# A change to a kernel

A Trainium2 kernel in raw Bass. Each change is traced through the code before it is run; then its result is given, and at the end why.

## The inputs

From the reference program:

~~~python
kernel_name = 'mk_adaln_d2_jaxref_r8_cc6af1'
~~~

The reference program's inputs, by name, type and shape:

~~~text
L0_attn_x: float32 [16, 256, 128]
L0_attn_Wq: float32 [128, 128]
L0_attn_Wk: float32 [128, 64]
L0_attn_Wv: float32 [128, 64]
L0_attn_Wo: float32 [128, 128]
L0_attn_head_scales: float32 [8]
L0_attn_head_dirs: float32 [8, 3]
L0_ffn_ln1_w: float32 [128]
L0_ffn_ln2_w: float32 [128]
L0_ffn_Wq: float32 [128, 128]
L0_ffn_Wk: float32 [128, 32]
L0_ffn_Wv: float32 [128, 32]
L0_ffn_Wo: float32 [128, 128]
L0_ffn_Wr: float32 [128, 8]
L0_ffn_Wg: float32 [8, 128, 256]
L0_ffn_Wu: float32 [8, 128, 256]
L0_ffn_Wd: float32 [8, 256, 128]
L0_c: float32 [16, 128]
L0_wmod: float32 [128, 768]
L1_attn_Wq: float32 [128, 128]
L1_attn_Wk: float32 [128, 128]
L1_attn_Wv: float32 [128, 128]
L1_attn_Wo: float32 [128, 128]
L1_ffn_Wr: float32 [128, 8]
L1_ffn_W1: float32 [8, 128, 512]
L1_ffn_W2: float32 [8, 512, 128]
L1_c: float32 [16, 128]
L1_wmod: float32 [128, 768]
~~~

## The kernel

This version passes the check below. Parts that the changes do not touch are left out, as marked.

~~~python
from contextlib import ExitStack
import numpy as np
import concourse.bass as bass
from concourse import mybir
ALU = mybir.AluOpType
ACT = mybir.ActivationFunctionType
F32 = mybir.dt.float32
F32R = mybir.dt.float32r
BF16 = mybir.dt.bfloat16
I32 = mybir.dt.int32
AX_X = mybir.AxisListType.X
P = 128
D = 128
S = 256
NB = 16
# ... lines 16 to 21 stand in the diff
E0, F0 = 8, 256
E1, F1 = 8, 512
CAP = TOKENS // E1
RING = 4
class Attn:
    def __init__(self, index, layer, mod, heads, kv, causal, window, scale):
        self.index = index
        self.layer = layer
        self.mod = mod
        self.parts = (1, 3, 4)[index]
        self.gates = ((0,), (2,), (0, 3))[index]
        self.heads = heads
        self.hd = D // heads
        self.kv = kv
        self.causal = causal
        self.window = window
# ... lines 38 to 42 left out
        self.pairs = heads // 2
        self.first = NB * index
    def q_cols(self):
        return 384 if self.causal else 512
# ... lines 47 to 51 left out
GROUPS = 4
HEADS_BEFORE = [0, NB * 8, NB * 24]
# ... lines 54 to 63 left out
def square_constants():
    a = np.arange(P)
    row, col = a[:, None], a[None, :]
    causal = np.where(col > row, MASKED, 0.0)
    window = np.where((col < 4) | (col >= row + 1), 0.0, MASKED)
    return np.stack([np.eye(P), causal, window, causal.T, window.T, row < col, np.ones((P, P))], 1).astype(np.float32)
def select_constants():
    out = np.zeros((P, 3, 4, GROUPS, P), np.float32)
    for c in CFGS:
        for g in range(GROUPS):
            for j in range(c.per_group):
                head = g * c.per_group + j
                kv = head // (c.heads // c.kv)
                for d in range(c.hd):
                    for slot, (qp, kp) in enumerate(((0, 0), (0, 1), (1, 0))):
# ... lines 79 to 82 left out
def max_place_constant():
    out = np.zeros((P, 2, GROUPS, P), np.float32)
    for c in CFGS[0:2]:
        for h in range(c.heads):
# ... lines 87 to 105 left out
def adaln_two_layers(nc, a, out):
    with ExitStack() as ctx:
        def sb(name, shape, dt=F32):
            return ctx.enter_context(nc.sbuf_tensor(name, shape, dt))
        def psum(name, shape, dt=F32):
            return ctx.enter_context(nc.psum_tensor(name, shape, dt))
        def sem(name):
            return ctx.enter_context(nc.semaphore(name))
        ps_max = psum("ps_max", [P, 2, 512])
# ... lines 115 to 118 left out
        work = (ps_work[:], ps_four[:, 3, :])
        x_all = sb("x_all", [P, NB * BLK, D])
        res_all = sb("res_all", [P, NB * BLK, D])
        res_words = res_all[:].rearrange("p a d -> p (a d)")
        squares = res_words[:, 0:7 * P].rearrange("p (n m) -> p n m", n=7)
# ... lines 124 to 130 stand in the diff
        max_place = sb("max_place", [P, 2, GROUPS, P], F32R)
        strips = sb("strips", [P, 2, 1 + 4 * 17])
        mod_t = sb("mod_t", [P, 2, 2, NB])
        expert_c = sb("expert_c", [P, 6, 8])
        half_neg = sb("half_neg", [P, 2])
        eps = sb("eps", [P, 2])
        one = sb("one", [P, 1])
# ... lines 138 to 157 left out
        mod = sb("mod", [P, RING, 4, D])
# ... lines 159 to 171 left out
        rope_a, rope_b = rope_ab[:, 0], rope_ab[:, 1]
        split = sb("split", [P, 2, 2, S], F32R)
        q_st = sb("q_st", [P, RING, GROUPS, S], F32R)
        k_st = sb("k_st", [P, RING, GROUPS, S], F32R)
# ... lines 176 to 182 stand in the diff
        o_strips = attn_f32[:, 2]
        recip = sb("recip", [P, 2, BLK * 16])
        o_both = sb("o_both", [P, 2, 2, S])
        o_tok = o_both[:, 0].rearrange("p a (k d) -> p a k d", d=D)
# ... lines 187 to 200 left out
        rt = mod[:].rearrange("p r a d -> p (r a d)").rearrange("p (n k e) -> p n k e", n=8, e=8)
# ... lines 202 to 231 left out
        pro_dve = sem("pro_dve")
# ... lines 233 to 262 left out
        k_mm = sem("k_mm")
        k_rope = sem("k_rope")
        k_sum = sem("k_sum")
        k_lo = sem("k_lo")
        v_mm = sem("v_mm")
# ... lines 268 to 276 stand in the diff
        exp_mm = sem("exp_mm")
        exp_done = sem("exp_done")
        values_mm = sem("values_mm")
        strips_out = sem("strips_out")
        combined = sem("combined")
# ... lines 282 to 332 left out
        X = a["L0_attn_x"].rearrange("b (k p) d -> p (b k) d", p=P)
        OUT = out.rearrange("b (k p) d -> p (b k) d", p=P)
        place_stage = res_words[:, 11 * P:11 * P + 2 * GROUPS * P]
        first_loads = [
            (ident, a["squares"][:, 0, :]), (c_rows[:, 0, :], a["L0_c"]), (c_rows[:, 1, :], a["L1_c"]),
# ... lines 338 to 342 left out
            (rope[:], a["rope"]), (strips[:], a["strips"]), (squares, a["squares"]),
# ... lines 344 to 356 left out
        ]
        def n_of(c, b):
            return b + c.first
        PREP = ["stat", "mod", "xhat", "sq", "hn", "ht", "q", "k", "qd", "v", "sel0", "sel1", "sel2", "sel3"]
        POST = ["combine", "ot", "y"]
# ... lines 362 to 368 stand in the diff
        def prep_names(c):
            return [n for n in PREP if n in order(c)]
        def post_names(c):
            return [n for n in order(c) if n in POST + ROUTE]
        NO_PE = ["stat", "xhat", "sq", "hn", "rstat", "rmul"]
# ... lines 374 to 377 left out
        def slots(c, with_post, with_prep, with_next):
            names = order(c)
            early = 3 * c.heads // 4
            table = [([], [], []) for _ in range(c.heads)]
            if with_next:
                for h in range(c.heads):
# ... lines 384 to 389 stand in the diff
        def opening(c):
            names = prep_names(c)
            return [(name, range(j * c.heads // len(names), (j + 1) * c.heads // len(names)))
                    for j, name in enumerate(names)]
# ... lines 394 to 401 left out
        def at_least(eng, semaphore, value):
            if not isinstance(value, int) or value > 0:
                eng.wait_ge(semaphore, value)
        def n_of(c, b):
            return b + c.first
        def pairs_until(c, b):
            if isinstance(b, int) and b < 0:
# ... lines 409 to 419 left out
        def heads_until(c, b):
            if isinstance(b, int) and b < 0:
                return HEADS_BEFORE[c.index]
            return (b + 1) * c.heads + HEADS_BEFORE[c.index]
# ... lines 424 to 426 left out
        def flags(b):
            if not isinstance(b, int):
# ... lines 429 to 465 left out
        def pool_moe(pool):
            def chunk(t, s):
                pool.wait_ge(moe_gated, t + 1)
                xs = x_all[:, bass.ds(t * 4, 4), :]
                nc.gpsimd.tensor_tensor(xs, xs, moe_y[:, s], ALU.add).then_inc(moe_done, 1)
# ... lines 471 to 521 left out
        def dve_prologue(dve):
            nc.vector.memset(dir_rows[:], 0.0).then_inc(pro_dve, 1)
            dve.wait_ge(loads, 16 * len(first_loads))
            dve.wait_ge(pro_dve, 1)
            nc.vector.tensor_tensor(dir_rows[:, 0, :].rearrange("p (h e) -> p h e", e=16)[:, :, 0:3],
                                    ident[0:8, 0:8].unsqueeze(2).to_broadcast([8, 8, 3]),
                                    dirs[:, 0:3].unsqueeze(1).to_broadcast([8, 8, 3]), ALU.mult).then_inc(pro_dve, 1)
            dve.wait_ge(pro_dve, 2)
            nc.vector.tensor_scalar(dir_rows[:, 1, :], dir_rows[:, 0, :], dirs[:, 3:4], None,
                                    ALU.mult).then_inc(pro_dve, 1)
            dve.wait_ge(pro_act, 1)
            e = rt[:, 0, 0:2 * NB // 8, :].rearrange("p a b -> p (a b)")
            nc.vector.tensor_scalar(e, e, 1.0, None, ALU.add).then_inc(pro_dve, 1)
            dve.wait_ge(pro_dve, 4)
            nc.vector.reciprocal(e, e).then_inc(pro_dve, 1)
            dve.wait_ge(pro_dve, 5)
            nc.vector.tensor_tensor(silu_c[:].rearrange("p l b -> p (l b)"), ps_work[:, 0:2 * NB], e,
                                    ALU.mult).then_inc(pro_dve, 1)
            dve.wait_ge(pro_dve, 6)
            dve.wait_ge(pro_pe, 2)
            nc.vector.scalar_tensor_tensor(dir_mix[:], ident, 0.25, ps_work[:, P:2 * P], ALU.mult,
                                           ALU.add).then_inc(pro_dve, 1)
            dve.wait_ge(pro_pe, 3)
            both = ps_work[:, 0:4 * NB].rearrange("p (l k b) -> p l k b", l=2, k=2)
# ... lines 546 to 551 stand in the diff
            def link(ins):
                chain[0] += 1
                ins.then_inc(rt_chain, 1)
                dve.wait_ge(rt_chain, chain[0])
            shape = [P, NB * BLK, 8]
# ... lines 557 to 559 left out
            def first_of(prob, best, hot):
                link(nc.vector.tensor_reduce(best, prob, AX_X, ALU.max))
                link(nc.vector.tensor_tensor(rt[:, 3], prob, wide(best), ALU.is_equal))
                link(nc.vector.tensor_tensor(rt[:, 3], rt[:, 3], index_down, ALU.mult))
                link(nc.vector.tensor_reduce(rt1[:, 5, :], rt[:, 3], AX_X, ALU.max))
                link(nc.vector.tensor_tensor(hot, rt[:, 3], wide(rt1[:, 5, :]), ALU.is_equal))
            dve.wait_ge(rt_logit, (layer + 1) * NB)
            link(nc.vector.tensor_reduce(rt1[:, 0, :], logits[:], AX_X, ALU.max))
            nc.vector.tensor_tensor(rt[:, 0], logits[:], wide(rt1[:, 0, :]), ALU.subtract).then_inc(rt_diff, 1)
            dve.wait_ge(rt_exp, layer + 1)
            link(nc.vector.tensor_reduce(rt1[:, 1, :], rt[:, 1], AX_X, ALU.add))
# ... lines 571 to 573 left out
            if layer == 0:
                link(nc.vector.scalar_tensor_tensor(rt[:, 4], rt[:, 2], -2.0, rt[:, 1], ALU.mult, ALU.add))
                first_of(rt[:, 4], rt1[:, 4, :], rt[:, 5])
                link(nc.vector.tensor_tensor(rt[:, 2], rt[:, 2], rt[:, 5], ALU.add))
                link(nc.vector.tensor_tensor(rt[:, 2], rt[:, 2], rt[:, 1], ALU.mult))
                link(nc.vector.tensor_reduce(rt1[:, 6, :], rt[:, 2], AX_X, ALU.add))
# ... lines 580 to 585 left out
            earlier = ps_max[:, 0, 0:n * 8].rearrange("p (k e) -> p k e", e=8)
            counts = ps_max[:, 1, 0:n * 8].rearrange("p (k e) -> p k e", e=8)
            link(nc.vector.tensor_copy(rt[:, 3], counts))
            src, dst = 3, 4
            shift = 1
            while shift < n:
                link(nc.vector.tensor_copy(rt[:, dst, 0:shift], rt[:, src, 0:shift]))
                link(nc.vector.tensor_tensor(rt[:, dst, shift:], rt[:, src, shift:], rt[:, src, 0:n - shift], ALU.add))
                src, dst = dst, src
                shift *= 2
            link(nc.vector.tensor_tensor(rt[:, src], rt[:, src], counts, ALU.subtract))
            link(nc.vector.tensor_tensor(rt[:, src], rt[:, src], earlier, ALU.add))
            link(nc.vector.tensor_tensor(rt[:, src], rt[:, src], rt[:, 2], ALU.mult))
            link(nc.vector.tensor_reduce(rt1[:, 6, :], rt[:, src], AX_X, ALU.add))
            link(nc.vector.tensor_tensor(rt[:, 5], rt[:, 2], expert_c[:, 1:2, :].to_broadcast(shape), ALU.mult))
            link(nc.vector.tensor_reduce(rt1[:, 7, :], rt[:, 5], AX_X, ALU.add))
            token = expert_c[:, 2:6, :].rearrange("p a b -> p (a b)")
            link(nc.vector.tensor_scalar(rt1[:, 8, :], rt1[:, 6, :], float(CAP), None, ALU.is_lt))
            link(nc.vector.tensor_tensor(rt1[:, 7, :], rt1[:, 7, :], rt1[:, 6, :], ALU.add))
            link(nc.vector.tensor_tensor(rt1[:, 9, :], rt1[:, 7, :], token, ALU.subtract))
            link(nc.vector.tensor_tensor(rt1[:, 9, :], rt1[:, 9, :], rt1[:, 8, :], ALU.mult))
            link(nc.vector.tensor_tensor(slot_put[:], rt1[:, 9, :], token, ALU.add))
            link(nc.vector.tensor_tensor(slot_get[:], rt1[:, 7, :], rt1[:, 8, :], ALU.mult))
            nc.vector.tensor_tensor(rt1[:, 3, :], rt1[:, 3, :], rt1[:, 8, :], ALU.mult).then_inc(routed, 1)
        def dve_moe(dve):
            dve_route(dve, 0)
            def chunk(t, s):
                last = t * 2 * E0
                def unit(u):
                    n = t * 2 * E0 + u
                    dve.wait_ge(tanh_done, n + 1)
                    nc.vector.scalar_tensor_tensor(gated[:, u % 2, :], tanh_g[:, u % 2, :], 1.0,
                                                   ps_four[:, 2 * (u % 2), :], ALU.add, ALU.mult).then_inc(gated_done, 1)
# ... lines 619 to 622 left out
                def accumulate(e):
# ... lines 624 to 629 left out
                    for k in range(4):
                        y = ps_max[:, e % 2, k * D:(k + 1) * D]
                        if e == 0:
                            ins = nc.vector.tensor_scalar(acc[:, k, :], y, weight_t[:, k, e:e + 1], None, ALU.mult)
                        else:
                            ins = nc.vector.scalar_tensor_tensor(acc[:, k, :], y, weight_t[:, k, e:e + 1],
                                                                 acc[:, k, :], ALU.mult, ALU.add)
                    ins.then_inc(acc_done, 1)
# ... lines 638 to 647 left out
                nc.vector.tensor_tensor(moe_y[:, s], acc[:], res_all[:, bass.ds(t * 4, 4), :], ALU.add
# ... lines 649 to 653 left out
                for k in range(2):
                    ins = nc.vector.tensor_tensor(moe_y[:, s, 2 * k:2 * k + 2, :], moe_y[:, s, 2 * k:2 * k + 2, :],
                                                  gates_all[:, bass.ds(t * 2 + k, 1), :].to_broadcast([P, BLK, D]),
                                                  ALU.mult)
                ins.then_inc(moe_gated, 1)
# ... lines 659 to 663 left out
        def dve_route1(dve):
            dve_route(dve, 1)
            def expert(e, s):
                dve.wait_ge(ffn_mm, e + 1)
                if not isinstance(e, int) or e >= 2:
                    dve.wait_ge(ffn_store[s], 8 * (e - s))
                nc.vector.tensor_copy(y_rows[:, s].rearrange("p k d -> p (k d)"), ps_max[:, s, :]).then_inc(ffn_out, 1)
# ... lines 671 to 676 left out
            for b in range(NB):
# ... lines 678 to 684 left out
                nc.vector.tensor_tensor(xs, xs, y_all[:, b * BLK:(b + 1) * BLK, :], ALU.add).then_inc(final_done, 1)
        def pe_prologue(pe):
# ... lines 687 to 691 left out
            pe.wait_ge(pro_dve, 6)
            nc.tensor.matmul(ps_work[:, P:2 * P], dir_rows[:, 0, :], dir_rows[:, 1, :], start=True, stop=True
                             ).then_inc(pro_pe, 1)
            pe.wait_ge(pro_dve, 7)
            for layer in range(2):
                for k in range(2):
                    last = nc.tensor.matmul(ps_work[:, (2 * layer + k) * NB:(2 * layer + k + 1) * NB],
# ... lines 699 to 705 stand in the diff
            def chunk(t):
                x_t = ht_all[:, bass.ds(t * 512, 512)]
                def up(u):
                    n = t * 2 * E0 + u
                    e, f = u // 2, u % 2
                    at_least(pe, act_done, n - 1)
                    for i, w in enumerate((wg, wu)):
# ... lines 713 to 715 left out
                def down(u):
# ... lines 717 to 721 left out
                    for k in range(4):
                        last = nc.tensor.matmul(ps_max[:, e % 2, k * D:(k + 1) * D], act_t[:, f, k * P:(k + 1) * P],
                                                wd[:, e, f, :], start=(f == 0 and k == 0), stop=(f == 1),
                                                skip_group_check=True)
# ... lines 726 to 734 left out
        def pe_route1(pe):
            pe.wait_ge(rt_onehot, 1)
            pe.wait_ge(max_done, HEADS_BEFORE[2] + NB * CFGS[2].heads)
            hot = one_hot[:].rearrange("p k e -> p (k e)")
            n = NB * BLK * 8
            nc.tensor.matmul(ps_max[:, 0, 0:n], upper_ones[:, 0, :], hot, start=True, stop=True)
            nc.tensor.matmul(ps_max[:, 1, 0:n], upper_ones[:, 1, :], hot, start=True, stop=True).then_inc(rt_rank_mm, 1)
            def expert(e, s):
# ... lines 743 to 754 left out
                for k in range(4):
                    for f in range(F1 // P):
                        last = nc.tensor.matmul(ps_max[:, s, k * D:(k + 1) * D], hid_t[:, s, f, k * P:(k + 1) * P],
# ... lines 758 to 766 left out
        def _(sp):
# ... lines 768 to 770 left out
            for dst, src in first_loads[0:5]:
                sp.dma_start(dst, src).then_inc(loads, 16)
            sp.dma_start(x_all[:, 0:k, :], X[:, 0:k, :]).then_inc(x_first, 16)
            for dst, src in first_loads[5:]:
                sp.dma_start(dst, src).then_inc(loads, 16)
# ... lines 776 to 778 left out
            for dst, src in late_loads:
                sp.dma_start(dst, src).then_inc(loads_late, 16)
# ... lines 781 to 791 left out
        def _(pool):
            def ones_column(c):
                if c.index > 0:
                    pool.wait_ge(values_mm, HEADS_BEFORE[c.index])
                v = v_all[:, 0:RING * BLK * c.kv * (c.hd + 1)].rearrange("p (n e) -> p n e", e=c.hd + 1)
                nc.gpsimd.memset(v[:, :, c.hd:c.hd + 1], 1.0).then_inc(ones_ready, 1)
            nc.gpsimd.memset(zeros, 0.0).then_inc(zeros_ready, 1)
            nc.gpsimd.memset(half_neg[:], -0.5)
            nc.gpsimd.memset(eps[:], LN_EPS)
            nc.gpsimd.memset(one[:], 1.0)
            ones_column(CFGS[0])
# ... lines 803 to 809 stand in the diff
                    src = w[:, 0, :].rearrange("p (h e) -> p h e", e=c.hd)
                    dst = w[:, 1, :].rearrange("p (h e) -> p h e", e=c.hd)
                    if c.layer == 0:
                        nc.gpsimd.tensor_copy(dst[:, :, 0:half], src[:, :, half:])
                        last = nc.gpsimd.tensor_copy(dst[:, :, half:], src[:, :, 0:half])
                    else:
                        nc.gpsimd.tensor_copy(dst[:, :, 0:half], src[:, :, 1::2])
                        last = nc.gpsimd.tensor_copy(dst[:, :, half:], src[:, :, 0::2])
# ... lines 818 to 820 left out
            def prep(c, b, r, name):
                n, r2 = n_of(c, b), r % 2
                if name == "stat":
                    pool.wait_ge(mv_done, n + 1)
                    nc.gpsimd.tensor_tensor(var_eps[:, r2, :], mean_var[:, r2, :, 1], eps[:], ALU.add
# ... lines 826 to 829 left out
                if name == "mod" and c.index > 0:
                    pool.wait_ge(mod_out, n + 1)
                    scale = mod[:, r, c.index, :]
                    nc.gpsimd.tensor_tensor(scale, scale, one[:].to_broadcast([P, D]), ALU.add).then_inc(mod_scale, 1)
                if c.index == 1:
                    if name == "xhat":
                        pool.wait_ge(h_mul, n - NB + 1)
                        nc.gpsimd.tensor_tensor(h_tok[:, r], h_tok[:, r],
                                                mod[:, r, 0:1, :].to_broadcast([P, BLK, D]), ALU.add
                                                ).then_inc(h_done, 1)
                    if name == "sq":
                        pool.wait_ge(ssq_done, n - NB + 1)
                        nc.gpsimd.tensor_tensor(ssq_eps[:, r2, :], ssq[:, r2, :], eps[:], ALU.add
# ... lines 843 to 846 left out
                if name in ("q", "k"):
# ... lines 848 to 853 left out
                    if c.index > 0 or i == 1:
                        nc.gpsimd.tensor_tensor(split[0:m, i, 0, :], rope_a[0:m, i, :], rope_b[0:m, i, :], ALU.add)
                        nc.gpsimd.tensor_tensor(rope_a[0:m, i, :], rope_a[0:m, i, :], rope_b[0:m, i, :],
                                                ALU.add).then_inc(sum_done, 1)
# ... lines 858 to 860 left out
                    else:
                        nc.gpsimd.tensor_tensor(rope_a[0:m, i, :], rope_a[0:m, i, :], rope_b[0:m, i, :],
                                                ALU.add).then_inc(sum_done, 1)
            def post(c, b, r, name):
                if name == "y" and c.index != 1:
                    pool.wait_ge(y_out, n_of(c, b) + 1)
                    xs = x_all[:, bass.ds(b * BLK, BLK), :]
                    nc.gpsimd.tensor_tensor(xs, xs, y_tok[:, r % 2], ALU.add).then_inc(x_done, 1)
                if name == "rstat":
                    m, r2 = routed_before(c, b), r % 2
                    if c.index == 1:
                        pool.wait_ge(rt_ssq, b + 1)
                        nc.gpsimd.tensor_tensor(var_eps_rt[:, r2, :], ssq_rt[:, r2, :], eps[:], ALU.add
                                                ).then_inc(rt_var, 1)
                    else:
                        pool.wait_ge(rt_mv, b + 1)
                        nc.gpsimd.tensor_tensor(var_eps_rt[:, r2, :], mean_var_rt[:, r2, :, 1], var_eps_rt[:, r2, :],
                                                ALU.add).then_inc(rt_var, 1)
# ... lines 879 to 881 left out
                if name == "rmul" and c.index == 2:
                    pool.wait_ge(rt_mul, routed_before(c, b) + 1)
                    nc.gpsimd.tensor_tensor(hn_rt[:, r % 2], hn_rt[:, r % 2],
                                            mod[:, r, 1:2, :].to_broadcast([P, BLK, D]), ALU.add).then_inc(rt_h, 1)
            def maxima(c, b, r, name):
                pass
            def start(c):
# ... lines 889 to 893 left out
                if c.index == 0:
                    pool.wait_ge(loads_late, 16 * len(late_loads))
                    nc.gpsimd.tensor_copy(upper_ones[:], squares[:, 5:7, :]).then_inc(ones_ready, 1)
# ... lines 897 to 910 left out
        def _(act):
            act_prologue(act)
            def load_select(c):
                at_least(act, sel_mm, 4 * c.first)
                act.wait_ge(sel_load, 16 * (c.index + 1))
                nc.scalar.copy(select[:].rearrange("p b g m -> p (b g m)"), stage).then_inc(select_ready, 1)
            def prep(c, b, r, name):
                n, r2 = n_of(c, b), r % 2
                if name == "mod":
# ... lines 920 to 923 left out
                    nc.scalar.copy(mod[:, r, 0:c.parts, :].rearrange("p a d -> p (a d)"),
                                   work[bank_of(c, name)][:, 0:c.parts * D]).then_inc(mod_out, 1)
                if name == "sq":
# ... lines 927 to 932 left out
                if name == "ht":
# ... lines 934 to 950 left out
                if name[:3] == "sel":
# ... lines 952 to 956 left out
                    src = work[bank_of(c, name)].rearrange("p (g s) -> p g s", g=2)
                    if j < 2:
                        nc.scalar.copy(dst, src).then_inc(sel_out, 1)
# ... lines 960 to 962 left out
            def post(c, b, r, name):
# ... lines 964 to 976 left out
                if name == "rht":
                    act.wait_ge(rt_ht_mm, m + 1)
                    src = work[bank_of(c, name)][:, 0:S]
# ... lines 980 to 983 left out
                    else:
                        nc.scalar.copy(ht_rt[:, r2, :], src).then_inc(rt_ht_out, 1)
# ... lines 986 to 991 left out
            def maxima(c, b, r, name):
# ... lines 993 to 997 left out
                nc.scalar.copy(max_t[0:c.heads, r2, :], work[bank_of(c, name)][0:c.heads, 0:S]).then_inc(mt_hi, 1)
# ... lines 999 to 1008 left out
            def pair_out(c, b, p):
                base = 32 * (p % 4)
                act.wait_ge(values_mm, HEADS_BEFORE[c.index] + b * c.heads + 2 * p + 2)
# ... lines 1012 to 1015 left out
            def segment(c, b, r):
                w = c.q_cols()
                for h, (_, before, behind) in enumerate(slots(c, *flags(b))):
                    walk(c, b, r, post, prep, maxima, before)
                    hn = HEADS_BEFORE[c.index] + b * c.heads + h
                    act.wait_ge(exp_mm, hn + 1)
# ... lines 1022 to 1039 left out
        def _(dve):
            dve_prologue(dve)
            def prep(c, b, r, name):
                n, r2 = n_of(c, b), r % 2
                if name == "stat":
                    if c.index == 0:
                        if isinstance(b, int) and b < 2:
# ... lines 1047 to 1063 left out
                if name == "mod":
                    dve.wait_ge(mod_out, n + 1)
                    for g, part in enumerate(c.gates):
                        gate = mod[:, r, part, :]
# ... lines 1068 to 1071 left out
                    for g, part in enumerate(c.gates):
# ... lines 1073 to 1076 left out
                    if c.index > 0 and isinstance(b, int) and b == 0:
                        dve.wait_ge(select_ready, c.index + 1)
                    for g, part in enumerate(c.gates):
                        dst = block_of(gates_all, b) if part >= 2 else mod[:, r, part, :]
                        last = nc.vector.tensor_tensor(dst, gate_tmp[:, g, 0, :], gate_tmp[:, g, 1, :], ALU.mult)
                    last.then_inc(gate_done, 1)
                if name == "xhat":
# ... lines 1084 to 1089 left out
                    if c.index == 1:
                        dve.wait_ge(xhat_done, n + 1)
                        dve.wait_ge(mod_scale, n - NB + 1)
                        nc.vector.tensor_tensor(h_tok[:, r], h_tok[:, r],
                                                mod[:, r, 1:2, :].to_broadcast([P, BLK, D]), ALU.mult
                                                ).then_inc(h_mul, 1)
                if name == "hn":
# ... lines 1097 to 1116 left out
            def post(c, b, r, name):
                n, r2 = n_of(c, b), r % 2
                if name == "combine":
                    dve.wait_ge(combined, n + 1)
                    at_least(dve, ot_mm, n)
                    rows = BLK * c.heads
                    po = work[bank_of(c, name)][:, 0:rows * (c.hd + 1)].rearrange("p (h e) -> p h e", e=c.hd + 1)
                    nc.vector.reciprocal(recip[:, r2, 0:rows], po[:, :, c.hd]).then_inc(recip_done, 1)
                    dve.wait_ge(recip_done, n + 1)
                    nc.vector.tensor_tensor(o_tok[:, r2].rearrange("p k (h e) -> p (k h) e", e=c.hd),
                                            po[:, :, 0:c.hd],
                                            recip[:, r2, 0:rows].unsqueeze(2).to_broadcast([P, rows, c.hd]),
                                            ALU.mult).then_inc(o_done, 1)
                if name == "y":
                    dve.wait_ge(y_mm, n + 1)
                    y = work[bank_of(c, name)][:, 0:S].rearrange("p (k d) -> p k d", k=BLK)
                    if c.index != 1:
                        if isinstance(b, int):
                            at_least(dve, x_done, NB * (c.index == 2) + b)
                        nc.vector.tensor_tensor(y_tok[:, r2], y, mod[:, r, 0:1, :].to_broadcast([P, BLK, D]),
                                                ALU.mult).then_inc(y_out, 1)
                    else:
                        nc.vector.tensor_tensor(y_tok[:, r2], y, h_tok[:, r], ALU.add).then_inc(y_out, 1)
# ... lines 1140 to 1155 left out
                if name == "rmul":
# ... lines 1157 to 1162 left out
                    else:
# ... lines 1164 to 1168 left out
                        dve.wait_ge(rt_xhat, b + 1)
                        dve.wait_ge(mod_scale, NB + b + 1)
                        nc.vector.tensor_tensor(hn_rt[:, r2], hn_rt[:, r2], mod[:, r, 2:3, :].to_broadcast([P, BLK, D]),
                                                ALU.mult).then_inc(rt_mul, 1)
# ... lines 1173 to 1188 stand in the diff
                    dve.wait_ge(mt_hi, n + 1)
                    nc.vector.tensor_tensor(max_t[32:32 + c.heads, r2, :], work[bank_of(c, name)][0:c.heads, 0:S],
                                            max_t[0:c.heads, r2, :].bitcast(F32), ALU.subtract).then_inc(mt_out, 1)
                else:
                    j = int(name[5])
                    dve.wait_ge(place_mm, 2 * n + j + 1)
                    half = q_st[:, r, 2 * j:2 * j + 2, :]
# ... lines 1196 to 1201 stand in the diff
                    prep(c, 1, 1, name)
                    for h in heads:
                        head_max(c, 0, 0, h)
                for name in MAXIMA:
                    maxima(c, 0, 0, name)
            def segment(c, b, r):
                for h, (max_heads, before, behind) in enumerate(slots(c, *flags(b))):
# ... lines 1209 to 1221 left out
        def _(pe):
            pe_prologue(pe)
            def prep(c, b, r, name, free):
                n, r2 = n_of(c, b), r % 2
                m = c.kv * c.hd
                bank = work[bank_of(c, name)]
                at_least(pe, *free)
                if name == "mod":
                    pe.wait_ge(c_bcast_done, n + 1)
                    nc.tensor.matmul(bank[:, 0:c.parts * D], c_bcast[:, r2, :],
                                     wmod[:, c.layer, c.mod:c.mod + c.parts * D],
                                     start=True, stop=True).then_inc(mod_mm, 1)
                if name == "ht":
                    if c.index == 1:
                        pe.wait_ge(hn_done, n - NB + 1)
                        src = hn_tok[:, r2]
                    else:
                        pe.wait_ge(xhat_done, n + 1)
                        src = h_tok[:, r]
                    for k in range(BLK):
                        last = nc.tensor.transpose(bank[:, k * P:(k + 1) * P], src[:, k, :], ident)
                    last.then_inc(ht_mm, 1)
                if name == "q":
                    pe.wait_ge(ht_out, n + 1)
                    for i in range(2):
                        last = nc.tensor.matmul(bank[:, i * S:(i + 1) * S], wq[:, c.index, i, :], h_t[:, r2, :],
                                                start=True, stop=True)
                    last.then_inc(q_mm, 1)
                if name == "k":
                    for i in range(2):
                        last = nc.tensor.matmul(bank[0:m, i * S:(i + 1) * S], wk[c.index][:, i, :],
                                                h_t[:, r2, :], start=True, stop=True)
                    last.then_inc(k_mm, 1)
                if name == "qd":
                    pe.wait_ge(q_sum, n + 1)
                    nc.tensor.matmul(bank[:, 0:S], dir_mix[:], rope_a[:, 0, :], start=True, stop=True
                                     ).then_inc(qd_mm, 1)
                if name == "v":
                    for k in range(BLK):
                        last = nc.tensor.matmul(bank[:, k * P:k * P + m], h_t[:, r2, k * P:(k + 1) * P],
                                                wv[c.index], start=True, stop=True)
                    last.then_inc(v_mm, 1)
                if name[:3] == "sel":
                    j = int(name[3])
                    i, rows = j // 2, (P, m)[j // 2]
                    if j % 2 == 0:
                        pe.wait_ge((q_lo, k_lo)[i], n + 1)
                    for g in range(2):
                        for part in range(2):
                            last = nc.tensor.matmul(bank[:, g * S:(g + 1) * S],
                                                    select[0:rows, 2 * i + part, 2 * (j % 2) + g, :],
                                                    split[0:rows, i, part, :], start=(part == 0), stop=(part == 1))
                    last.then_inc(sel_mm, 1)
            def post(c, b, r, name, free):
                n, r2 = n_of(c, b), r % 2
                bank = work[bank_of(c, name)]
                pe.wait_ge(*free)
                if name == "combine":
                    pe.wait_ge(strips_out, pairs_until(c, b))
                    w = 4 * (c.hd + 1)
                    columns = bank[:, 0:BLK * c.heads * (c.hd + 1)].rearrange(
                        "p (k g j i e) -> p k g i j e", k=BLK, g=c.pairs // 4, i=2, e=c.hd + 1)
                    for k in range(BLK):
                        for g in range(c.pairs // 4):
                            for i in range(2):
                                at = i * S + k * P
                                last = nc.tensor.matmul(columns[:, k, g, i], o_strips[:, g, at:at + P],
                                                        strips[:, c.kind, 1:1 + w], start=True, stop=True)
                    last.then_inc(combined, 1)
                if name == "ot":
                    pe.wait_ge(o_done, n + 1)
                    for k in range(BLK):
                        last = nc.tensor.transpose(bank[:, k * P:(k + 1) * P], o_tok[:, r2, k, :], ident)
                    last.then_inc(ot_mm, 1)
                if name == "y":
                    pe.wait_ge(ot_out, n + 1)
                    for k in range(BLK):
                        last = nc.tensor.matmul(bank[:, k * P:(k + 1) * P], o_t[:, r2, k * P:(k + 1) * P],
                                                wo[:, c.index, :], start=True, stop=True)
                    last.then_inc(y_mm, 1)
                if name == "rht":
# ... lines 1303 to 1306 left out
                    for k in range(BLK):
                        last = nc.tensor.transpose(bank[:, k * P:(k + 1) * P], hn_rt[:, r2, k, :], ident)
                    last.then_inc(rt_ht_mm, 1)
                if name == "rlog":
                    pe.wait_ge(rt_ht_out, routed_before(c, b) + 1)
                    for k in range(BLK):
                        last = nc.tensor.matmul(bank[:, k * 8:(k + 1) * 8], ht_rt[:, r2, k * P:(k + 1) * P],
                                                wr[:, c.layer, :], start=True, stop=True)
                    last.then_inc(rt_logit_mm, 1)
            def max_scores(c, b, r, h):
                n = n_of(c, b)
                hn = HEADS_BEFORE[c.index] + b * c.heads + h
                g, base = h // c.per_group, (h % c.per_group) * c.strip
                rows = slice(base, base + c.krows)
                if h == 0:
                    pe.wait_ge(sel_out, 4 * n + 4)
# ... lines 1323 to 1339 stand in the diff
                                                k_st[rows, r, g, :], start=True, stop=True)
                    last.then_inc(max_mm, 1)
            def exp_scores(c, b, r, h):
                n = n_of(c, b)
                hn = HEADS_BEFORE[c.index] + b * c.heads + h
                g, base = h // c.per_group, (h % c.per_group) * c.strip
                rows = slice(base, base + c.krows + 2)
                if h == 0:
                    pe.wait_ge(place_done, 2 * n + 2)
                if h >= 3:
                    pe.wait_ge(exp_done, hn - 2)
                elif isinstance(b, int) and b == 0:
                    at_least(pe, exp_done, HEADS_BEFORE[c.index])
                else:
                    at_least(pe, exp_done, hn + 1 - (h + c.heads - max(k for k in range(c.heads) if k % 3 == h)))
                bank = ps_exp[:, h % 3, :]
# ... lines 1356 to 1367 stand in the diff
                last = nc.tensor.matmul(bank[:, S:S + w], k_st[rows, r, g, P:S], q_st[rows, r, g, second],
                                        start=False, stop=True, skip_group_check=True)
                last.then_inc(exp_mm, 1)
            def values(c, b, r, h):
                hn = HEADS_BEFORE[c.index] + b * c.heads + h
                pe.wait_ge(exp_done, hn + 1)
# ... lines 1374 to 1377 left out
                kv = h // (c.heads // c.kv)
                for kb in range(BLK):
                    first = P if c.causal and kb == 1 else 0
                    last = nc.tensor.matmul(ps_out[0:c.hd + 1, (h % 2) * S + first:(h % 2 + 1) * S],
                                            v_tok[c.index][:, r, kb, kv, :],
                                            probs[:, h % 4, kb * S:kb * S + S - first],
                                            start=(kb == 0), stop=(kb == 1), skip_group_check=True)
                last.then_inc(values_mm, 1)
            def maxima(c, b, r, name, free):
                n, r2 = n_of(c, b), r % 2
# ... lines 1388 to 1397 stand in the diff
                    last.then_inc(mt_mm, 1)
                else:
                    j = int(name[5])
                    pe.wait_ge(mt_out, n + 1)
                    for g in range(2):
                        last = nc.tensor.matmul(bank[:, g * S:(g + 1) * S], max_place[:, c.kind, 2 * j + g, :],
                                                max_t[:, r2, :], start=True, stop=True)
                    last.then_inc(place_mm, 1)
            readers = {"mod": (mod_out, 1, 1), "ht": (ht_out, 1, 1), "q": (q_rope, 1, 1), "k": (k_rope, 1, 1),
                       "v": (v_out, 1, 1), "combine": (o_done, 1, 1), "ot": (ot_out, 1, 1), "y": (y_out, 1, 1),
                       "rows": (mt_out, 1, 1), "place0": (place_done, 2, 1), "place1": (place_done, 2, 2)}
# ... lines 1409 to 1427 left out
            def start(c):
                if c.index == 2:
                    free = {0: (rt_logit, NB), 1: (act_done, TOKENS // 512 * 2 * E0)}
                else:
                    free = {0: (y_out, c.first), 1: (o_done, c.first)}
# ... lines 1433 to 1440 left out
                for name, heads in opening(c):
                    prep_step(c, 1, 1, name)
                    for h in heads:
# ... lines 1444 to 1446 left out
            def segment(c, b, r):
# ... lines 1448 to 1450 left out
                for h, (max_heads, before, behind) in enumerate(slots(c, *flags(b))):
# ... lines 1452 to 1457 left out
                    elif flags(b)[0]:
                        values(c, b - 1, (r - 1) % RING, c.heads - 2 + h)
                    walk(c, b, r, *steps, behind)
            def finish(c):
                for h in (c.heads - 2, c.heads - 1):
# ... lines 1463 to 1472 left out
_SHAPES = {"squares": square_constants, "rope": rope_tables, "experts": expert_constants,
# ... lines 1474 to 1494 left out
~~~

## The check

Each version is built for the chip and then run in the instruction-level simulator with its race detector on. The run must end, and the outputs must be finite and agree with the reference within bounds. A version can fail by a data race, a semaphore race, a deadlock, NaN or inf, wrong values, a read of memory that it has not written, or a refusal by the build. The simulator fills memory that was never written with NaN and refuses most reads of bytes that still belong to an earlier tile.

## Change 1, to the kernel above

~~~diff
--- before.py
+++ after.py
@@ -16,6 +16,7 @@
 BLK = S // P
 TOKENS = NB * S
 LN_EPS = 1e-5
+LEAST = -3e38
 MASKED = -1e30
 CLIP = 100.0
 RSQRT_D = float(D) ** -0.5
@@ -124,7 +125,7 @@
         ident_sb = sb("ident", [P, P])
         ident = ident_sb[:]
         ident_bf = sb("ident_bf", [P, P], BF16)
-        masks = sb("masks", [P, 4, P], BF16)
+        masks = sb("masks", [P, 2, P], BF16)
         upper_ones = sb("upper_ones", [P, 2, P], BF16)
         rope = sb("rope", [P, 4, S])
         select = sb("select", [P, 4, GROUPS, P], F32R)
@@ -176,7 +177,9 @@
         v_all = sb("v_all", [P, RING * BLK * 16 * 9])
         v_tok = [v_all[:, 0:RING * BLK * c.kv * (c.hd + 1)].rearrange(
             "p (r k h e) -> p r k h e", r=RING, k=BLK, h=c.kv) for c in CFGS]
-        row_max = sb("row_max", [P, 2, 3, 16])
+        row_max = sb("row_max", [P, 2, BLK, 16])
+        wait_cell = sb("wait_cell", [P, 6])
+        q_masks = sb("q_masks", [P, 3, P])
         max_t = sb("max_t", [P, 2, S], F32R)
         attn_f32 = sb("attn_f32", [P, 4, 2, 512])
         probs = attn_f32[:, 0:2].rearrange("p a b c -> p (a b) c")
@@ -268,9 +271,9 @@
         v_out = sem("v_out")
         sel_mm = sem("sel_mm")
         sel_out = sem("sel_out")
+        window_open = sem("window_open")
         max_mm = sem("max_mm")
         max_done = sem("max_done")
-        max_all = sem("max_all")
         mt_mm = sem("mt_mm")
         mt_hi = sem("mt_hi")
         mt_out = sem("mt_out")
@@ -362,7 +365,7 @@
         MAXIMA = ["rows", "place0", "place1"]
         ROUTE = ["rstat", "rmul", "rht", "rlog"]
         def order(c):
-            return (["stat", "mod", "combine", "xhat", "ot"] + (["sq", "y", "hn", "ht"] if c.index == 1 else ["ht", "y"])
+            return (["stat", "combine", "mod", "xhat", "ot"] + (["sq", "y", "hn", "ht"] if c.index == 1 else ["ht", "y"])
                     + (["q", "k", "qd", "v", "sel0", "sel1", "sel2", "rows", "sel3"] if c.index == 0 else
                        ["q", "k", "rstat", "v", "sel0", "rmul", "sel1", "sel2", "rht", "sel3", "rows", "rlog"])
                     + ["place0", "place1"])
@@ -384,6 +387,8 @@
                     table[h * early // c.heads][0].append(h)
             for j, name in enumerate(names):
                 at = 2 + j * (2 * c.heads - 2) // len(names)
+                if name == "combine":
+                    at = max(at, 3)
                 if (name in POST + ROUTE and with_post) or (name in PREP and with_prep) or (name in MAXIMA and with_next):
                     table[at // 2][1 + at % 2].append(name)
             return table
@@ -546,6 +551,10 @@
             nc.vector.tensor_copy(mod_t[:, :, 0, :], both[:, :, 0, :])
             nc.vector.tensor_scalar(mod_t[:, :, 1, :], both[:, :, 1, :], 1.0, None, ALU.add).then_inc(pro_dve, 1)
             nc.vector.memset(o_strips, 0.0)
+            nc.vector.tensor_copy(q_masks[:, 0, :], squares[:, 1, :])
+            nc.vector.tensor_copy(q_masks[:, 1, :], squares[:, 2, :])
+            nc.vector.tensor_copy(q_masks[:, 2, :], squares[:, 1, :]).then_inc(pro_dve, 1)
+            dve.wait_ge(pro_dve, 9)
             nc.vector.tensor_copy(max_place[:].rearrange("p k g m -> p (k g m)"), place_stage).then_inc(pro_dve, 1)
         chain = [0]
         def dve_route(dve, layer):
@@ -699,7 +708,7 @@
                                             wmod[:, layer, k * D:(k + 1) * D], silu_c[:, layer, :],
                                             start=True, stop=True)
             last.then_inc(pro_pe, 1)
-            pe.wait_ge(pro_dve, 9)
+            pe.wait_ge(pro_dve, 10)
             pe.wait_ge(ones_ready, 2)
         def pe_moe(pe):
             pe.wait_ge(rt_logit, NB)
@@ -803,7 +812,7 @@
             nc.gpsimd.memset(max_t[:].bitcast(F32), 0.0).then_inc(ones_ready, 1)
             pool.wait_ge(loads, 16 * len(first_loads))
             nc.gpsimd.tensor_copy(ident_bf[:], squares[:, 0, :])
-            nc.gpsimd.tensor_copy(masks[:], squares[:, 1:5, :])
+            nc.gpsimd.tensor_copy(masks[:], squares[:, 3:5, :])
             def rotate(c):
                 for w in (wq[:, c.index], wk[c.index]):
                     half = c.hd // 2
@@ -1173,16 +1182,23 @@
             def head_max(c, b, r, h):
                 n, r2 = n_of(c, b), r % 2
                 hn = HEADS_BEFORE[c.index] + b * c.heads + h
-                parts = 3 if c.causal else 2
                 dve.wait_ge(max_mm, hn + 1)
+                if c.causal:
+                    nc.vector.tensor_copy(wait_cell[:, h % 4:h % 4 + 1], one[:])
                 if h == 0:
                     at_least(dve, mt_mm, n - 1)
-                src = ps_max[:, h % 2, 0:c.q_cols()].rearrange("p (k s) -> p k s", k=parts)
-                nc.vector.tensor_reduce(row_max[:, r2, 0:parts, h], src, AX_X, ALU.max).then_inc(max_done, 1)
-                if h == c.heads - 1 and c.causal:
-                    dve.wait_ge(max_done, hn + 1)
-                    nc.vector.tensor_tensor(row_max[:, r2, 1, 0:c.heads], row_max[:, r2, 1, 0:c.heads],
-                                            row_max[:, r2, 2, 0:c.heads], ALU.max).then_inc(max_all, 1)
+                    if c.causal and not isinstance(n, int):
+                        nc.vector.tensor_copy(wait_cell[:, 4 + r2:5 + r2], one[:])
+                if c.causal:
+                    for k, (first, last) in enumerate(((0, P), (P, 3 * P))):
+                        ins = nc.vector.tensor_tensor_reduce(
+                            ps_max[:, h % 2, first:last], ps_max[:, h % 2, first:last],
+                            q_masks[:].rearrange("p n m -> p (n m)")[:, first:last], 1.0, LEAST, ALU.add, ALU.max,
+                            row_max[:, r2, k, h:h + 1])
+                    ins.then_inc(max_done, 1)
+                else:
+                    src = ps_max[:, h % 2, 0:c.q_cols()].rearrange("p (k s) -> p k s", k=BLK)
+                    nc.vector.tensor_reduce(row_max[:, r2, :, h], src, AX_X, ALU.max).then_inc(max_done, 1)
             def maxima(c, b, r, name):
                 n, r2 = n_of(c, b), r % 2
                 if name == "rows":
@@ -1196,6 +1212,9 @@
                     nc.vector.tensor_tensor(half, half.bitcast(F32), work[bank_of(c, name)].rearrange("p (g s) -> p g s", g=2),
                                             ALU.add).then_inc(place_done, 1)
             def start(c):
+                if c.index == 1:
+                    nc.vector.memset(q_masks[:, 1, :], 0.0).then_inc(window_open, 1)
+                    dve.wait_ge(window_open, 1)
                 for name in prep_names(c):
                     prep(c, 0, 0, name)
                 for name, heads in opening(c):
@@ -1323,17 +1342,9 @@
                 at_least(pe, max_done, hn - 1)
                 bank = ps_max[:, h % 2, :]
                 if c.causal:
-                    nc.tensor.matmul(bank[:, 0:P], ident_bf[:], masks[:, 0, :], start=True, stop=False,
-                                     skip_group_check=True)
-                    nc.tensor.matmul(bank[:, 2 * P:3 * P], ident_bf[:], masks[:, 0, :], start=False, stop=False,
-                                     skip_group_check=True)
-                    if c.window:
-                        nc.tensor.matmul(bank[:, P:2 * P], ident_bf[:], masks[:, 1, :], start=False, stop=False,
-                                         skip_group_check=True)
-                    nc.tensor.matmul(bank[:, 0:P], q_st[rows, r, g, 0:P], k_st[rows, r, g, 0:P], start=False,
-                                     stop=True, skip_group_check=True)
-                    nc.tensor.matmul(bank[:, P:3 * P], q_st[rows, r, g, P:S], k_st[rows, r, g, :], start=False,
-                                     stop=True, skip_group_check=True).then_inc(max_mm, 1)
+                    nc.tensor.matmul(bank[:, 0:P], q_st[rows, r, g, 0:P], k_st[rows, r, g, 0:P], start=True, stop=True)
+                    nc.tensor.matmul(bank[:, P:3 * P], q_st[rows, r, g, P:S], k_st[rows, r, g, :], start=True,
+                                     stop=True).then_inc(max_mm, 1)
                 else:
                     for k in range(BLK):
                         last = nc.tensor.matmul(bank[:, k * S:(k + 1) * S], q_st[rows, r, g, k * P:(k + 1) * P],
@@ -1356,12 +1367,12 @@
                 second = slice(P, S) if c.causal else slice(0, S)
                 w = second.stop - second.start
                 if c.causal:
-                    nc.tensor.matmul(bank[:, 0:P], ident_bf[:], masks[:, 2, :], start=True, stop=False,
+                    nc.tensor.matmul(bank[:, 0:P], ident_bf[:], masks[:, 0, :], start=True, stop=False,
                                      skip_group_check=True)
-                    nc.tensor.matmul(bank[:, S:S + P], ident_bf[:], masks[:, 2, :], start=False, stop=False,
+                    nc.tensor.matmul(bank[:, S:S + P], ident_bf[:], masks[:, 0, :], start=False, stop=False,
                                      skip_group_check=True)
                     if c.window:
-                        nc.tensor.matmul(bank[:, P:S], ident_bf[:], masks[:, 3, :], start=False, stop=False,
+                        nc.tensor.matmul(bank[:, P:S], ident_bf[:], masks[:, 1, :], start=False, stop=False,
                                          skip_group_check=True)
                 nc.tensor.matmul(bank[:, 0:S], k_st[rows, r, g, 0:P], q_st[rows, r, g, :], start=not c.causal,
                                  stop=True, skip_group_check=True)
@@ -1388,10 +1399,7 @@
                 bank = work[bank_of(c, name)]
                 pe.wait_ge(*free)
                 if name == "rows":
-                    if c.causal:
-                        pe.wait_ge(max_all, n + 1)
-                    else:
-                        pe.wait_ge(max_done, HEADS_BEFORE[c.index] + (b + 1) * c.heads)
+                    pe.wait_ge(max_done, HEADS_BEFORE[c.index] + (b + 1) * c.heads)
                     for k in range(BLK):
                         last = nc.tensor.transpose(bank[0:c.heads, k * P:(k + 1) * P],
                                                    row_max[:, r2, k, 0:c.heads], ident)
~~~

### Trace

1. The diff, in order:
- `LEAST = -3e38` is new. `masks` shrinks from [P,4,P] to [P,2,P] BF16.
- `row_max` goes from [P,2,3,16] to [P,2,2,16]. `wait_cell` [P,6] and `q_masks` [P,3,P] fp32 are new.
- Semaphore `window_open` replaces `max_all`.
- `order` puts `combine` before `mod`; `slots` forces combine to `at >= 3`.
- `dve_prologue` gains three copies, one increment and a wait on 9; PE now waits for `pro_dve` 10.
- Pool fills `masks` from `squares[:, 3:5]`.
- `head_max` uses `tensor_tensor_reduce` in place on `ps_max`, plus `wait_cell` copies.
- DVE `start` for index 1 clears `q_masks[:, 1]`.
- `max_scores` loses its mask matmuls; `exp_scores` uses masks 0 and 1; `rows` waits on `max_done` only.

2. Space. `masks` frees 512 bytes and `row_max` frees 128. `q_masks` adds 1536 and `wait_cell` 24 before padding. Net growth is about 0.9 KiB per partition. The total cannot be formed from the printed lines. One semaphore replaces another.

3. Mask contents. `squares` is stacked as eye, causal, window, causal.T, window.T, row<col, ones. Slice 3:5 is causal.T and window.T, which `exp_scores` formerly read as masks 2 and 3 and now reads as 0 and 1. The same bytes are added. `q_masks` flat is causal at 0:128, window at 128:256, causal at 256:384. The removed matmuls put causal at bank columns 0:P and 2P:3P and window at P:2P. The layouts agree.

4. Is the window slice right for every causal config? The old code added it only under `c.window`. The new code always adds `q_masks[:, 1]`, zeroed at `if c.index == 1`. This fits a windowed config 0 and an open config 1. The CFGS lines are left out, so that assignment is not visible. Nothing printed contradicts it.

5. Prologue counts. The increments give: dir_rows 1, product 2, scaled 3, e+1 4, reciprocal 5, silu 6, dir_mix 7, mod_t 8, third q_masks copy 9, max_place 10. `dve.wait_ge(pro_dve, 9)` closes the write of `q_masks` before later DVE reads. It matters, because the Trainium skill's Vector page says DRAIN does not make same-engine read-after-write safe. PE waits 10, so `max_place` is still covered. `squares` has arrived by `dve.wait_ge(loads, 16 * len(first_loads))`. Pool still reads `squares` in its own start, so the region stays live well past these copies.

6. Is the new reduce legal? Its inputs are one PSUM fp32 tensor and one SBUF fp32 tensor, and its output is fp32 in PSUM. The limit of one PSUM tensor input holds, and the 4-byte write rule holds. All operands start at partition 0. The accumulator goes to a [P,1] SBUF column. With op0 add, scale 1.0, op1 max and start -3e38 (finite in fp32), k=0 gives the max over 0:128 and k=1 over 128:384. The second covers what columns 1 and 2 of the old `row_max` held, so dropping the merge and `max_all` loses nothing.

7. Bank order in `ps_max`. At hn=0 and 1 PE runs freely into banks 0 and 1. At hn=2 it waits `max_done >= 1`, so both reduces of head 0 are done with bank 0: the increment sits on the second, and VectorE is strict FIFO. At hn=9, the wait is 8. DVE waits `max_mm >= hn+1`, attached to PE's last matmul, and matmuls complete in program order. The in-place PSUM write is therefore enclosed on both sides. The two reduces touch disjoint columns.

8. `has_written`. Both matmuls now have start=True. The second clears the bits of the whole bank, columns 0:P included. Nothing later accumulates into those columns, and data is not cleared. Columns 0:384 are overwritten fresh each time, so DVE's in-place data cannot leak into a later head.

9. `row_max` reuse. Head 0 of block n waits `mt_mm >= n-1`, so the transpose of block n-2 has read slot r2. For n=2 that is 1; for n=15 it is 14. `rows` waits `max_done` at HEADS_BEFORE+(b+1)*heads: 8 for block 0 of config 0, 128 for block 15. Every column is written by then.

10. `wait_cell`. Does `one[:]` exist by then? Pool's memset of `one` precedes both `ones_ready` increments; PE waits `ones_ready` 2 before any score matmul, and DVE reads after `max_mm`. Closed by `pe.wait_ge(ones_ready, 2)`. Is rewriting column h%4 ordered? At head hn, `max_mm >= hn+1` implies PE saw `max_done >= hn-1`, so head hn-2 is finished, and head hn-4 with it. Columns 4 and 5 recur every two blocks. That is ordered as well.

11. The clear in `start(1)`. Could it overtake config 0's readers of `q_masks[:, 1]`? DVE has passed `place_mm` of block 15, which PE issues only after `rows` waited for all 128 of `max_done`. Every reader is finished. `dve.wait_ge(window_open, 1)` covers the later reads.

12. Order swap. `bank_of` is left out; if it alternates over PE steps, combine moves to bank 0 and mod to bank 1, and the others stay. Entering config 1, mod takes bank 1 with free `(o_done, 16)`. The 16th combine followed exp scores that waited for block 15's `place_done`, so earlier users of bank 1 are read out. Bank 0 is guarded by `y_out` 16, after combine, ot and y. ot over combine needs `o_done n+1`, which it waits for.

13. Slots. Config 0: 8 heads, 18 names; combine j=1 gives 2, raised to 3; mod j=2 gives 2+28//18=3; xhat 4. Config 1: 16 heads, 23 names; combine 2+30//23=3, mod 4. Order is kept. Slot 3 is behind head 1, after PE issues `values(..., c.heads - 1)`, as combine needs. The old config 0 already had combine at 3.

14. Deadlock question: PE's mod now sits behind combine, which waits for `strips_out`. ACT's mod waits for PE. If ACT ran its slot-3 steps ahead of the last `pair_out`, a cycle would form. The ACT segment after `exp_mm` is left out. PE places values before `walk(..., behind)`, and the clamp to 3 matches such an order, but the line cannot be shown.

15. No fault is found in the printed lines. The riskiest new access is DVE's in-place write of `ps_max`, closed by `at_least(pe, max_done, hn - 1)` and the `max_mm` wait. What remains uncertain is the unseen ACT order in step 14 and the window assignment in step 4. The forecast is a pass, with deadlock as the next most likely result.

Verdict before the run: it passes the check (chance of passing: 77 in 100).

### Result

The version passed the check.

## Why change 1 passed

A near version failed with a data race:

~~~text
RaceCondition: Single-core race (core 0)
WRITE(masked_junk) without proper synchronization with prior op WRITE(masked_junk) which is DVE instruction #41, but this WRITE is only synchronized with DVE instructions through #38.
Prior Instruction I-4505 : DVE TENSOR_TENSOR_REDUCE_ADD_MAX out=[dt.float32@masked_junk_set:[[256, 128], [1, 128]], dt.float32@row_max_set:[[64, 128], [1, 1]]] in=[dt.float32@ps_max_set:[[1024, 128], [1, 128]], dt.float32@q_masks_set:[[384, 128], [1, 128]], -300000000000000000000000000000000000000, 1] isa_opcode=174 verify=True op_name=TENSOR_TENSOR_REDUCE_ADD_MAX rd1_en=True subdim=0 shape=CustomDveShape.TTSS imm2=0.0 row=1 perf_max=0 stateful=False 
[cut]
~~~

From that version to this one:

~~~diff
--- before.py
+++ after.py
@@ -179,7 +179,6 @@
             "p (r k h e) -> p r k h e", r=RING, k=BLK, h=c.kv) for c in CFGS]
         row_max = sb("row_max", [P, 2, BLK, 16])
+        wait_cell = sb("wait_cell", [P, 6])
         q_masks = sb("q_masks", [P, 3, P])
-        wait_cell = sb("wait_cell", [P, 2])
-        masked_junk = sb("masked_junk", [P, S])
         max_t = sb("max_t", [P, 2, S], F32R)
         attn_f32 = sb("attn_f32", [P, 4, 2, 512])
@@ -1186,13 +1185,13 @@
                 dve.wait_ge(max_mm, hn + 1)
                 if c.causal:
-                    nc.vector.tensor_copy(wait_cell[:, 0:1], one[:])
+                    nc.vector.tensor_copy(wait_cell[:, h % 4:h % 4 + 1], one[:])
                 if h == 0:
                     at_least(dve, mt_mm, n - 1)
                     if c.causal and not isinstance(n, int):
-                        nc.vector.tensor_copy(wait_cell[:, 1:2], one[:])
+                        nc.vector.tensor_copy(wait_cell[:, 4 + r2:5 + r2], one[:])
                 if c.causal:
                     for k, (first, last) in enumerate(((0, P), (P, 3 * P))):
                         ins = nc.vector.tensor_tensor_reduce(
-                            masked_junk[:, 0:last - first], ps_max[:, h % 2, first:last],
+                            ps_max[:, h % 2, first:last], ps_max[:, h % 2, first:last],
                             q_masks[:].rearrange("p n m -> p (n m)")[:, first:last], 1.0, LEAST, ALU.add, ALU.max,
                             row_max[:, r2, k, h:h + 1])
~~~

The easiest place to break was the full-width output that `tensor_tensor_reduce` must write besides its maximum. The near version sent it to one `masked_junk[:, 0:last - first]`: `k` = 0 wrote columns 0:128 and `k` = 1 wrote 0:256, with `then_inc(max_done, 1)` only after the second. The message blames two writes of `masked_junk`. The prior is instruction #41, 128 columns wide, and the later write is synchronized only through #38. The later one is likely the `k` = 1 reduce of the same head.

The passing line writes `ps_max[:, h % 2, first:last]` in place. Within a head, the outputs 0:128 and 128:384 are disjoint. Two heads later, `at_least(pe, max_done, hn - 1)` holds PE off the bank until the reduces of `hn - 2` are done, and `dve.wait_ge(max_mm, hn + 1)` carries that order back to DVE.

`wait_cell` was changed along with it. Column 0 was rewritten every head, while the waits order only head `hn - 2` and earlier. With `h % 4`, rewrites within a block are four heads apart. No run shows a race on the old column: the near version ran with it, and the printed part of its message names only `masked_junk`.

The deciding rule comes from the message: overlapping DVE writes need synchronization, queue order not being enough. The Vector page states the related hazard for a same-engine read after write.

The trace in hindsight. The forecast was right. Steps 7 and 10 decided it: disjoint columns plus the `max_done` and `max_mm` waits close the in-place write, and the same chain orders `wait_cell` after `hn - 2`. Recounted: `max_done` 1 at head 2 and 8 at head 9, `mt_mm` 1 and 14, `pro_dve` 9 and 10, 18 and 23 names, combine at 3 in both configurations, 920 bytes of growth.

Step 12 rested on the left-out `bank_of`, step 4 on the left-out `CFGS`, and step 14 on the left-out ACT order; step 13 did not work out the slots of config 2. The pass settles these doubts for the simulator run: no deadlock, and values within bounds. It settles nothing about the chip.

To carry over. When a fused VectorE reduce gains a mandatory full-width output, or a small cell is rewritten per iteration, find the previous writer of the same bytes on that engine and name the semaphore wait that orders the two; the checker here did not accept queue order alone.
